# Reordering the ScalarE exponentials in the two edge phases and sharing the last phase's residual add between VectorE and GpSimd

A Trainium2 kernel in raw Bass, reviewed for correctness before it was run.

## The reference

~~~python
import numpy as np
import jax
import jax.numpy as jnp
def _softmax(x, axis=-1):
    return jax.nn.softmax(x, axis=axis)
def _gelu(x):
    return jax.nn.gelu(x, approximate=True)
def _silu(x):
    return jax.nn.silu(x)
def _sigmoid(x):
    return jax.nn.sigmoid(x)
def _layernorm(x, axis=-1, eps=1e-05):
    m = jnp.mean(x, axis=axis, keepdims=True)
    v = jnp.var(x, axis=axis, keepdims=True)
    return (x - m) / jnp.sqrt(v + eps)
def _scatter_add(tgt, idx, src, axis=0):
    return tgt.at[idx].add(src)
def _segment_sum(src, seg, n):
    return jax.ops.segment_sum(src, seg, n)
kernel_name = 'mk_gnn_resnorm_d4_gnn_r32_349134'
def setup_inputs(seed: int=0):
    np.random.seed(seed)
    _w = jnp.asarray
    def _rec_inputs():
        import jax
        import jax.numpy as jnp
        _gk = jax.random.key(seed)
        x = -0.0006008 + 1.001 * jax.random.normal(jax.random.fold_in(_gk, 1), (50000, 256), jnp.float32)
        src = jax.random.randint(jax.random.fold_in(_gk, 2), (25000,), 0, 50000, jnp.int32)
        dst = jax.random.randint(jax.random.fold_in(_gk, 3), (25000,), 0, 50000, jnp.int32)
        _o = jnp.argsort(dst, stable=True)
        src = src[_o]
        dst = dst[_o]
        edge_attr_256 = 2.93046e-05 + 1.00006 * jax.random.normal(jax.random.fold_in(_gk, 13), (25000, 256), jnp.float32)
        edge_attr_64 = 0.000189758 + 1.00013 * jax.random.normal(jax.random.fold_in(_gk, 14), (25000, 64), jnp.float32)
        return (x, src, dst, edge_attr_256, edge_attr_64)
    x, src, dst, edge_attr_256, edge_attr_64 = _rec_inputs()
    def _L0_gnn_setup():
        import jax, jax.numpy as jnp
        import numpy as np
        N, E, D = (10000, 10000, 256)
        BN_EPS = 1e-05
        key = jax.random.key(seed)
        ks = jax.random.split(key, 9)
        x = jax.random.normal(ks[0], (N, D), dtype=jnp.float32)
        edge_index = jax.random.randint(ks[1], (2, E), 0, N, dtype=jnp.int64)
        edge_embed = jax.random.normal(ks[2], (E, D), dtype=jnp.float32)
        s = 1.0 / np.sqrt(D)
        W1 = jax.random.uniform(ks[3], (D, D), jnp.float32, -s, s)
        b1 = jax.random.uniform(ks[4], (D,), jnp.float32, -s, s)
        gamma = jnp.ones((D,), jnp.float32)
        beta = jnp.zeros((D,), jnp.float32)
        W2 = jax.random.uniform(ks[5], (D, D), jnp.float32, -s, s)
        b2 = jax.random.uniform(ks[6], (D,), jnp.float32, -s, s)
        eps = jnp.zeros((1,), jnp.float32)
        return {'x': x, 'edge_index': edge_index, 'edge_embed': edge_embed, 'W1': W1, 'b1': b1, 'gamma': gamma, 'beta': beta, 'W2': W2, 'b2': b2, 'eps': eps}
    _L0_gnn_all = _L0_gnn_setup()
    _L0_gnn_in = {k: v for k, v in _L0_gnn_all.items() if k in ('W1', 'b1', 'gamma', 'beta', 'W2', 'b2', 'eps')}
    del _L0_gnn_all
    def _L1_gnn_setup():
        import jax, jax.numpy as jnp
        import numpy as np
        N_NODES = 50000
        N_EDGES = 25000
        NODE_IN = 256
        EDGE_OUT = 64
        GLOBAL_IN = 128
        NODE_OUT = 256
        HIDDEN = 512
        N_GRAPHS = 64
        key = jax.random.key(seed)
        ks = jax.random.split(key, 8)
        x = jax.random.normal(ks[0], (N_NODES, NODE_IN), dtype=jnp.float32)
        edge_index = jax.random.randint(ks[1], (2, N_EDGES), 0, N_NODES, dtype=jnp.int64)
        edge_attr = jax.random.normal(ks[2], (N_EDGES, EDGE_OUT), dtype=jnp.float32)
        u = jax.random.normal(ks[3], (N_GRAPHS, GLOBAL_IN), dtype=jnp.float32)
        batch = jnp.sort(jax.random.randint(ks[4], (N_NODES,), 0, N_GRAPHS, dtype=jnp.int64))
        in_dim = NODE_IN + EDGE_OUT + GLOBAL_IN
        b1s = 1.0 / np.sqrt(in_dim)
        b2s = 1.0 / np.sqrt(HIDDEN)
        W1 = jax.random.uniform(ks[5], (in_dim, HIDDEN), dtype=jnp.float32, minval=-b1s, maxval=b1s)
        b1 = jnp.zeros((HIDDEN,), dtype=jnp.float32)
        W2 = jax.random.uniform(ks[6], (HIDDEN, NODE_OUT), dtype=jnp.float32, minval=-b2s, maxval=b2s)
        b2 = jnp.zeros((NODE_OUT,), dtype=jnp.float32)
        return {'x': x, 'edge_index': edge_index, 'edge_attr': edge_attr, 'u': u, 'batch': batch, 'W1': W1, 'b1': b1, 'W2': W2, 'b2': b2}
    _L1_gnn_all = _L1_gnn_setup()
    _L1_gnn_in = {k: v for k, v in _L1_gnn_all.items() if k in ('u', 'W1', 'b1', 'W2', 'b2')}
    del _L1_gnn_all
    def _L2_gnn_setup():
        import jax, jax.numpy as jnp
        import numpy as np
        N, E, IN_DIM, H, D = (50000, 25000, 256, 8, 32)
        ALPHA = 0.2
        key = jax.random.key(seed)
        ks = jax.random.split(key, 6)
        feat = jax.random.normal(ks[0], (N, IN_DIM), dtype=jnp.float32)
        src = jax.random.randint(ks[1], (E,), 0, N, dtype=jnp.int32)
        dst = jax.random.randint(ks[2], (E,), 0, N, dtype=jnp.int32)
        W = jax.random.normal(ks[3], (IN_DIM, H * D), dtype=jnp.float32) * 0.05
        attn_l = jax.random.normal(ks[4], (H, D), dtype=jnp.float32)
        attn_r = jax.random.normal(ks[5], (H, D), dtype=jnp.float32)
        return {'feat': feat, 'src': src, 'dst': dst, 'W': W, 'attn_l': attn_l, 'attn_r': attn_r}
    _L2_gnn_all = _L2_gnn_setup()
    _L2_gnn_in = {k: v for k, v in _L2_gnn_all.items() if k in ('W', 'attn_l', 'attn_r')}
    del _L2_gnn_all
    def _L3_gnn_setup():
        import jax, jax.numpy as jnp
        import numpy as np
        N_NODES = 50000
        N_EDGES = 25000
        F_IN = 256
        HEADS = 4
        C_OUT = 64
        NEG_SLOPE = 0.2
        key = jax.random.key(seed)
        k0, k1, k2, k3, k4, k5 = jax.random.split(key, 6)
        x = jax.random.normal(k0, (N_NODES, F_IN), dtype=jnp.float32)
        edge_index = jax.random.randint(k1, (2, N_EDGES), 0, N_NODES, dtype=jnp.int64)
        s = 1.0 / np.sqrt(F_IN)
        W = jax.random.uniform(k2, (HEADS * C_OUT, F_IN), minval=-s, maxval=s, dtype=jnp.float32)
        att_src = jax.random.normal(k3, (HEADS, C_OUT), dtype=jnp.float32) * 0.1
        att_dst = jax.random.normal(k4, (HEADS, C_OUT), dtype=jnp.float32) * 0.1
        bias = jnp.zeros((HEADS * C_OUT,), dtype=jnp.float32)
        return {'x': x, 'edge_index': edge_index, 'W': W, 'att_src': att_src, 'att_dst': att_dst, 'bias': bias}
    _L3_gnn_all = _L3_gnn_setup()
    _L3_gnn_in = {k: v for k, v in _L3_gnn_all.items() if k in ('W', 'att_src', 'att_dst', 'bias')}
    del _L3_gnn_all
    return {'x': x, 'src': src, 'dst': dst, 'edge_attr_256': edge_attr_256, 'edge_attr_64': edge_attr_64, 'L0_gnn_W1': _L0_gnn_in['W1'], 'L0_gnn_b1': _L0_gnn_in['b1'], 'L0_gnn_gamma': _L0_gnn_in['gamma'], 'L0_gnn_beta': _L0_gnn_in['beta'], 'L0_gnn_W2': _L0_gnn_in['W2'], 'L0_gnn_b2': _L0_gnn_in['b2'], 'L0_gnn_eps': _L0_gnn_in['eps'], 'L1_gnn_u': _L1_gnn_in['u'], 'L1_gnn_W1': _L1_gnn_in['W1'], 'L1_gnn_b1': _L1_gnn_in['b1'], 'L1_gnn_W2': _L1_gnn_in['W2'], 'L1_gnn_b2': _L1_gnn_in['b2'], 'L2_gnn_W': _L2_gnn_in['W'], 'L2_gnn_attn_l': _L2_gnn_in['attn_l'], 'L2_gnn_attn_r': _L2_gnn_in['attn_r'], 'L3_gnn_W': _L3_gnn_in['W'], 'L3_gnn_att_src': _L3_gnn_in['att_src'], 'L3_gnn_att_dst': _L3_gnn_in['att_dst'], 'L3_gnn_bias': _L3_gnn_in['bias']}
def reference(x, src, dst, edge_attr_256, edge_attr_64, L0_gnn_W1, L0_gnn_b1, L0_gnn_gamma, L0_gnn_beta, L0_gnn_W2, L0_gnn_b2, L0_gnn_eps, L1_gnn_u, L1_gnn_W1, L1_gnn_b1, L1_gnn_W2, L1_gnn_b2, L2_gnn_W, L2_gnn_attn_l, L2_gnn_attn_r, L3_gnn_W, L3_gnn_att_src, L3_gnn_att_dst, L3_gnn_bias):
    import jax
    import jax.numpy as jnp
    def _L0_gnn_ref(x, edge_index, edge_embed, W1, b1, gamma, beta, W2, b2, eps):
        import jax, jax.numpy as jnp
        import numpy as np
        N, E, D = (10000, 10000, 256)
        BN_EPS = 1e-05
        row, col = (edge_index[0], edge_index[1])
        msg = x[col] * edge_embed
        agg = jax.ops.segment_sum(msg, row, num_segments=x.shape[0])
        h = (1.0 + eps) * x + agg
        h1 = h @ W1 + b1
        mean = jnp.mean(h1, axis=0)
        var = jnp.mean(jnp.square(h1 - mean), axis=0)
        h1 = (h1 - mean) * jax.lax.rsqrt(var + BN_EPS) * gamma + beta
        h1 = jax.nn.relu(h1)
        return h1 @ W2 + b2
    def _L1_gnn_ref(x, edge_index, edge_attr, u, batch, W1, b1, W2, b2):
        import jax, jax.numpy as jnp
        import numpy as np
        N_NODES = 50000
        N_EDGES = 25000
        NODE_IN = 256
        EDGE_OUT = 64
        GLOBAL_IN = 128
        NODE_OUT = 256
        HIDDEN = 512
        N_GRAPHS = 64
        n = x.shape[0]
        src = edge_index[0]
        sums = jax.ops.segment_sum(edge_attr, src, num_segments=n)
        counts = jax.ops.segment_sum(jnp.ones((edge_attr.shape[0],), edge_attr.dtype), src, num_segments=n)
        edge_attr_agg = sums / jnp.maximum(counts, 1.0)[:, None]
        u_expanded = u[batch]
        combined = jnp.concatenate([x, edge_attr_agg, u_expanded], axis=1)
        h = jax.nn.relu(combined @ W1 + b1)
        return h @ W2 + b2
    def _L2_gnn_ref(feat, src, dst, W, attn_l, attn_r):
        import jax, jax.numpy as jnp
        import numpy as np
        N, E, IN_DIM, H, D = (50000, 25000, 256, 8, 32)
        ALPHA = 0.2
        n = feat.shape[0]
        ft = (feat @ W).reshape(n, H, D)
        a1 = jnp.einsum('nhd,hd->nh', ft, attn_l)
        a2 = jnp.einsum('nhd,hd->nh', ft, attn_r)
        e = jax.nn.leaky_relu(a1[src] + a2[dst], negative_slope=ALPHA)
        m = jax.ops.segment_max(e, dst, num_segments=n)
        ex = jnp.exp(e - m[dst])
        s = jax.ops.segment_sum(ex, dst, num_segments=n)
        alpha = ex / s[dst]
        msg = ft[src] * alpha[:, :, None]
        out = jax.ops.segment_sum(msg, dst, num_segments=n)
        return jax.nn.elu(out.reshape(n, H * D))
    def _L3_gnn_ref(x, edge_index, W, att_src, att_dst, bias):
        import jax, jax.numpy as jnp
        import numpy as np
        N_NODES = 50000
        N_EDGES = 25000
        F_IN = 256
        HEADS = 4
        C_OUT = 64
        NEG_SLOPE = 0.2
        N = x.shape[0]
        H, C = att_src.shape
        loops = jnp.arange(N, dtype=edge_index.dtype)
        src = jnp.concatenate([edge_index[0], loops])
        dst = jnp.concatenate([edge_index[1], loops])
        h = (x @ W.T).reshape(N, H, C)
        a_s = jnp.einsum('nhc,hc->nh', h, att_src)
        a_d = jnp.einsum('nhc,hc->nh', h, att_dst)
        e = jax.nn.leaky_relu(a_s[src] + a_d[dst], NEG_SLOPE)
        m = jax.ops.segment_max(e, dst, num_segments=N)
        m = jnp.where(jnp.isfinite(m), m, 0.0)
        p = jnp.exp(e - m[dst])
        denom = jax.ops.segment_sum(p, dst, num_segments=N)
        alpha = p / (denom[dst] + 1e-16)
        msg = alpha[:, :, None] * h[src]
        out = jax.ops.segment_sum(msg, dst, num_segments=N)
        out = out.reshape(N, H * C) + bias
        out = jax.nn.elu(out) + x
        return out
    edge_index = jnp.stack([src, dst])
    batch0 = jnp.zeros((50000,), jnp.int32)
    x = _layernorm(x + _L0_gnn_ref(x, edge_index, edge_attr_256, L0_gnn_W1, L0_gnn_b1, L0_gnn_gamma, L0_gnn_beta, L0_gnn_W2, L0_gnn_b2, L0_gnn_eps), axis=-1)
    x = _layernorm(x + _L1_gnn_ref(x, edge_index, edge_attr_64, L1_gnn_u, batch0, L1_gnn_W1, L1_gnn_b1, L1_gnn_W2, L1_gnn_b2), axis=-1)
    x = _layernorm(x + _L2_gnn_ref(x, src, dst, L2_gnn_W, L2_gnn_attn_l, L2_gnn_attn_r), axis=-1)
    x = _layernorm(x + _L3_gnn_ref(x, edge_index, L3_gnn_W, L3_gnn_att_src, L3_gnn_att_dst, L3_gnn_bias), axis=-1)
    return x
_drawn_inputs = setup_inputs
def setup_inputs(seed=0):
    import zlib
    import numpy as np
    out = dict(_drawn_inputs(seed))
    spreads = {'L0_gnn_gamma': (1.0, 0.2),
     'L0_gnn_beta': (0.0, 0.1),
     'L1_gnn_b1': (0.0, 0.1),
     'L1_gnn_b2': (0.0, 0.1),
     'L3_gnn_bias': (0.0, 0.1)}
    factors = {'L0_gnn_b1': 8.0, 'L2_gnn_attn_r': 2.764, 'L3_gnn_att_src': 3.07, 'L3_gnn_att_dst': 7.865}
    for name, (base, spread) in spreads.items():
        noise = np.random.default_rng([zlib.crc32(name.encode()), seed]).standard_normal(out[name].shape)
        drawn = base * np.exp(spread * noise) if base else spread * noise
        out[name] = jnp.asarray(drawn.astype(out[name].dtype))
    for name, factor in factors.items():
        out[name] = (out[name] * factor).astype(out[name].dtype)
    return out
~~~

## The kernel before

This version passed the check below.

Parts that the change does not touch are left out, as marked.

~~~python
import numpy as np
import concourse.bass as bass
from concourse import mybir
from contextlib import ExitStack
class Step:
    def __init__(self, s, b, n):
        self.s, self.b, self.n = s, b, n
    def plus(self, d):
        t = self.b + d
        return Step(self.s + d, t % 2, self.n + t // 2)
    def known(self):
        return isinstance(self.s, int)
def run_steps(eng, total, body, start=0, peel=2, tail=2):
    first, last = (start + peel + 1) // 2, (start + total - tail) // 2
    for s in range(start, 2 * first):
        body(Step(s, s % 2, s // 2))
    with eng.Fori(first, last) as n:
        body(Step(2 * n, 0, n))
        body(Step(2 * n + 1, 1, n))
    for s in range(2 * last, start + total):
        body(Step(s, s % 2, s // 2))
def at(s):
# ... lines 23 to 37 left out
def run_beats(eng, total, body, period, peel=4, tail=4, start=0):
# ... lines 39 to 44 left out
    for s in range(period * last, start + total):
        body(beat(s, period))
class Signal:
    def __init__(self, sem, base=0):
        self.sem, self.base = sem, base
    def after(self, n):
        return Signal(self.sem, self.base + n)
def wait(eng, signal, value):
    if isinstance(value, int) and value <= 0:
        return
    if isinstance(signal, Signal):
        eng.wait_ge(signal.sem, signal.base + value)
    else:
        eng.wait_ge(signal, value)
def gnn_program(nc, x, src, dst, ea256, ea64,
# ... lines 60 to 63 left out
    ALU = mybir.AluOpType
    ACT = mybir.ActivationFunctionType
    AXX = mybir.AxisListType.X
    P = 128
    N, D = x.shape
    E, DE = ea64.shape
    HID = w1_1.shape[1]
    H2, H3 = al_2.shape[0], as_3.shape[0]
    FH = D // P
    KH = HID // P
    J = 4
    STEP = P * J
    BIG = 1.0e30
    LN_EPS = 1e-5
    SLOPE = 0.2
    NS = -(-N // STEP)
    NLAST = (N - (NS - 1) * STEP) // J
    ES = -(-E // STEP)
    ELAST = (E - (ES - 1) * STEP) // J
    assert (NS - 1) * STEP + NLAST * J == N and (ES - 1) * STEP + ELAST * J == E
    C = J * (-(-E // (P * J)))
    EFULL = E // C
    EREM = E - EFULL * C
    CS = C // J
    assert EFULL == P - 1 and EREM > 1
    TROWS = 3 * P * (-(-(N + J * P + 1) // (3 * P)))
    TW0 = D + DE + 4
    AW = 16
    TW = D + AW
    SC, MC = D, D + AW // 2
    tab0 = nc.dram_tensor("tab0", [TROWS, TW0], F32).ap()
    tab = nc.dram_tensor("tab", [N, TW], F32).ap()
    EP = P * C
    xd_d = nc.dram_tensor("xd_d", [EP, D], F32).ap()
    raw_d = nc.dram_tensor("raw_d", [EP, TW], F32).ap()
    xl_d = nc.dram_tensor("xl_d", [EP, D], F32).ap()
    fe_d = nc.dram_tensor("fe_d", [P * NS * J, 1], I32).ap()
    h1_d = nc.dram_tensor("h1_d", [NS, P, FH, STEP], F32).ap()
    x2_d = nc.dram_tensor("x2_d", [N, D], F32).ap()
    x3_d = nc.dram_tensor("x3_d", [N, D], F32).ap()
    WC = D + 2 * H3
# ... lines 105 to 113 left out
    with ctx:
        def sb(name, shape, dt=F32):
            return ctx.enter_context(nc.sbuf_tensor(name, shape, dt))
        def sem(name):
            return ctx.enter_context(nc.semaphore(name))
# ... lines 119 to 142 left out
        expo = sb("expo", [P, 2 * J])
        lneps = sb("lneps", [P, 2 * J])
        bnA = sb("bnA", [P, FH])
        bnB = sb("bnB", [P, FH])
        IDX = sb("IDX", [P, 4, C], I32)
# ... lines 148 to 154 left out
        NEG = sb("NEG", [P, CS, H2, J + 1])
        KEEP = sb("KEEP", [P, CS, H2, J + 1])
        FIRST = sb("FIRST", [P, C], I32)
        EID = sb("EID", [P, C], I32)
        FE = sb("FE", [P, NS * J], I32)
        CT = {L: sb(f"CT{L}", [P, P]) for L in (2, 3)}
# ... lines 161 to 164 left out
        ARENA = 32 * 1024
# ... lines 166 to 187 left out
        psum = ctx.enter_context(nc.psum_tensor("psum", [P, 8, 512], F32))
# ... lines 189 to 194 left out
        PHASES = []
# ... lines 196 to 204 left out
        NX, NC, NR, NGR, GRP = 3, 3, 19, 6, 6
        UNROLLED = NX * NC * ES
# ... lines 207 to 210 left out
        TRI = [j * (j + 1) // 2 * P for j in range(J + 1)]
# ... lines 212 to 227 left out
        NSLOT = NR + len(borrowed)
# ... lines 229 to 251 left out
        PADROW = N + J * P
        NFILL = TROWS // (3 * P)
        FILL = 12
# ... lines 255 to 338 left out
        def p1_gpsimd(pool):
# ... lines 340 to 361 left out
            pool.memset(expo[:, :], -0.5).then_inc(s_c["id"], 1)
            pool.memset(lneps[:, :], LN_EPS).then_inc(s_c["id"], 1)
            pool.wait_ge(q["idx"], 64)
            def gather(i):
# ... lines 366 to 523 left out
        HEAD = NS - 6
        NHEAD, NREST = HEAD * STEP, N - HEAD * STEP
        tA = take([FH, 1])
        p2_end = cursor[0]
        MEAN = 2 * FH + 6
        p2 = {k: sem(f"p2_{k}") for k in ("h", "tr", "hT", "mm", "h1", "st", "fin", "sq")}
        NB = 4
# ... lines 531 to 533 left out
        USES = [(NS + NB - 1 - b) // NB for b in range(NB)]
# ... lines 535 to 556 left out
        def p2_vector(v):
# ... lines 558 to 597 left out
            v.wait_ge(r["fin"], MEAN)
            v.tensor_scalar(tA, mvb[:, :, 1:2], LN_EPS, None, ALU.add).then_inc(r["fin"], 1)
            v.wait_ge(r["sq"], 1)
            v.tensor_tensor(out=bnA[:, :], in0=tA[:, :, 0], in1=colv[:, 1, :], op=ALU.mult).then_inc(r["fin"], 1)
# ... lines 602 to 666 left out
        class Norm:
            def __init__(self, sems):
                self.st = take([J, 6])
                self.mv = take([J, 2])
                self.ve = take([J])
                self.rs = take([J])
                self.hold = take([1])
                self.s = sems
            def stats(self, v, k, r):
                for j in range(J):
                    v.bn_stats(self.st[:, j, :], r[:, j, :]).then_inc(self.s["st"], 1)
                wait(v, self.s["ve"], k.s)
                v.wait_ge(self.s["st"], J * (k.s + 1))
                v.memset(self.hold, 0.0)
                for j in range(J):
                    v.bn_aggr(self.mv[:, j, :], self.st[:, j, :]).then_inc(self.s["mv"], 1)
            def rstd(self, pool, k):
                pool.wait_ge(self.s["mv"], J * (k.s + 1))
                pool.tensor_tensor(out=self.ve, in0=self.mv[:, :, 1], in1=lneps[:, 0:J], op=ALU.add).then_inc(self.s["ve"], 1)
                wait(pool, self.s["y"], J * k.s)
                pool.wait_ge(self.s["ve"], k.s + 1)
                pool.tensor_tensor(out=self.rs, in0=self.ve, in1=expo[:, 0:J], op=ALU.pow).then_inc(self.s["rs"], 1)
            def scale(self, v, k, r, y):
                v.wait_ge(self.s["rs"], k.s + 1)
# ... lines 691 to 707 left out
        lonec = take([2, J])
        lnA = Norm({k: sem(f"lnA_{k}") for k in ("st", "mv", "ve", "rs", "y")})
        lnB = Norm({k: sem(f"lnB_{k}") for k in ("st", "mv", "ve", "rs", "y")})
        p3 = {k: sem(f"p3_{k}") for k in ("y", "xb", "mmA", "rA", "mx", "rc", "em", "tr", "T", "hidw", "hidr",
                                          "x1b", "mmB", "rB")}
# ... lines 713 to 719 left out
        LATE = 8
# ... lines 721 to 726 left out
        BA, BT, BR, BB = 0, 2, 3, 6
        HB = (BR, BR + 1, BR + 2, BA + 1)
# ... lines 729 to 874 left out
        def p3_vector(v):
# ... lines 876 to 894 left out
            def second(k):
# ... lines 896 to 906 left out
                for j in range(J):
# ... lines 908 to 913 left out
                    elif j == 2:
                        v.wait_ge(lonely["lvar"], 3 * k.s + 2)
                        v.tensor_scalar(lonev[:, k.b, :], lone[:, 1, :], 0.25, 0.25 * LN_EPS, ALU.mult, ALU.add).then_inc(lonely["lvar"], 1)
                    v.tensor_scalar(x2[:, k.b, j, :], x1b[:, k.b, j, :], lnB.mv[:, j, 0:1], lnB.rs[:, j:j + 1],
                                    ALU.subtract, ALU.mult).then_inc(lnB.s["y"], 1)
# ... lines 919 to 992 left out
        NG = 4
        AHEAD = 3
        F0, NF = 2, 6
        NEGATE, QUARTER = -1.0, 0.25
# ... lines 997 to 1054 left out
        few = take([6])
        e2 = {k: Signal(sem(f"e2_{k}")) for k in
              ("tab", "rowd", "zero", "head", "hrow", "ev", "chain", "eL", "M", "d", "w", "s", "tail", "cf", "B", "A", "S", "xc",
               "mn", "ex", "u", "r", "nm", "end", "spread", "top", "wx", "wT", "old", "z", "wf", "new", "fix", "fixed")}
        e2.update(tr=Signal(p2["tr"], NS), mm=Signal(p2["mm"], FH * NS), st=Signal(lnA.s["st"], J * NS), mv=Signal(lnA.s["mv"], J * NS),
                  ve=Signal(lnA.s["ve"], NS), rs=Signal(lnA.s["rs"], NS), y=Signal(lnA.s["y"], J * NS))
        e2_gs = [Signal(e1_xg[b], 16 * J * sum(min(GRP, ES - GRP * h) for h in range(b, -(-ES // GRP), NGR))) for b in range(NG)]
        e2_gd = [Signal(n_x[b], 16 * USES[b]) for b in range(NG)]
        e2_xl = [Signal(n_t[b], 16 * USES[b]) for b in range(NG)]
        e2_rw = [Signal(n_w[b], 16 * USES[b]) for b in range(NG)]
        e2_sc = [Signal(s_xd[b], XD3[b]) for b in range(NG)]
        CHAIN = 6
        def turns(b):
# ... lines 1068 to 1095 left out
        def e2_gpsimd(pool):
# ... lines 1097 to 1104 left out
            def scatter(s, j):
                c = J * s + j
                wait(pool, e2["y"], c + 1)
                pool.indirect_dma_start(out=x3_d[:, :], out_offset=bass.IndirectOffsetOnAxis(ap=IDX[:, 2, c:c + 1], axis=0),
                                        in_=y2[:, s % NG, j, :], in_offset=None, bounds_check=N - 1, oob_is_err=False).then_inc(e2_sc[s % NG].sem, 16)
            def rstd(n, ve, neg, rs, nm, busy):
                wait(pool, e2["ve"], 2 * n + 2)
                wait(pool, e2["y"], busy)
                pool.tensor_tensor(out=rs, in0=ve, in1=expo[:, 0:ve.shape[1]], op=ALU.pow).then_inc(e2["rs"].sem, 1)
                wait(pool, e2["rs"], n + 1)
                pool.tensor_tensor(out=nm, in0=neg, in1=rs, op=ALU.mult).then_inc(e2["nm"].sem, 1)
# ... lines 1116 to 1186 left out
                pe.matmul(psum[:, F0 + 2, h * (D // H2):(h + 1) * (D // H2)], wT2[:, h, :], endrow2[:, h * (D // H2):(h + 1) * (D // H2)], start=True, stop=True)
            for h in range(H2):
                done = pe.matmul(psum[:, F0 + 3, h:h + 1], wT2[:, h, :], endrow2[:, SC2 + h:SC2 + h + 1], start=True, stop=True)
            done.then_inc(e2["spread"].sem, 1)
        def e2_scalar(act):
            def ev(s, j):
                wait(act, e2["tr"], J * s + j + 1)
                wait(act, e2["mm"], J * s + j - 1)
                act.activation(xT2[:, j % 2, :, :], psum[:, j % 2, :].rearrange("p (i n) -> p i n", n=P), ACT.Copy).then_inc(e2["ev"].sem, 1)
            def ex(s):
                wait(act, e2["d"], 2 * (s + 1))
                wait(act, e2["cf"], 3 * (s - 1))
                act.activation(ww2[:, 2 * (s % 2):2 * (s % 2) + 2, :, 1:J + 1], dd2, ACT.Exp).then_inc(e2["w"].sem, 1)
            def tail(s):
                wait(act, e2["s"], s + 1)
                wait(act, e2_rw[s % NG], 16 * (s // NG))
                act.activation(row2[:, s % NG, :, D:TW].rearrange("p j (t h) -> p t j h", t=2),
                               ms2[:, s % 2, :, :, 1:J + 1].rearrange("p t h j -> p t j h"), ACT.Copy).then_inc(e2["tail"].sem, 1)
            def relu_exp(n, rows, out, u):
                wait(act, e2["u"], u)
                act.activation(out, rows, ACT.Relu, scale=-1.0).then_inc(e2["mn"].sem, 1)
                wait(act, e2["mn"], n + 1)
                act.activation(out, out, ACT.Exp, scale=-1.0).then_inc(e2["ex"].sem, 1)
            def normed(s):
                wait(act, e2["nm"], s + 1)
                wait(act, e2_xl[s % NG], 16 * (s // NG))
                wait(act, e2_sc[s % NG], 16 * J * (s // NG))
                for j in range(J):
                    act.activation(y2[:, s % NG, j, :], rr2[:, s % 2, j, :], ACT.Identity, bias=nm2[:, s % 2, j:j + 1],
                                   scale=rs2[:, s % 2, j:j + 1]).then_inc(e2["y"].sem, 1)
            wait(act, e2["zero"], 5)
            for j in range(J):
                ev(0, j)
            for s in range(CS):
                ex(s)
                if s + 1 < CS:
                    for j in range(J):
                        ev(s + 1, j)
                if s > 0:
                    normed(s - 1)
                tail(s)
                wait(act, e2["S"], J * (s + 1))
                relu_exp(s, row2[:, s % NG, :, 0:D], un2, s)
            wait(act, e2["top"], 3)
            act.activation(zb2, zb2, ACT.Exp).then_inc(e2["wx"].sem, 1)
            normed(CS - 1)
            wait(act, e2["spread"], 2)
            act.activation(wT2, psum[:, F0:F0 + H2 // 4, :].rearrange("p a (h n) -> p (a h) n", n=P), ACT.Copy).then_inc(e2["wT"].sem, 1)
            wait(act, e2["z"], 2)
            act.activation(wf2, df2, ACT.Exp).then_inc(e2["wf"].sem, 1)
            wait(act, e2["new"], 9)
            relu_exp(CS, newrow2, fixy2, CS)
        TABS = 26
        def e2_vector(v):
            t = [0]
            def link(ins):
                t[0] += 1
                ins.then_inc(e2["tab"].sem, 1)
                wait(v, e2["tab"], t[0])
            for a in (row2[:, NG - 1, J - 1, :], adx2, ee2, ms2, ww2):
                v.memset(a, 0.0).then_inc(e2["zero"].sem, 1)
            wait(v, e2["rowd"], 1)
            link(v.tensor_scalar(pick, psum[:, 7, 0:P], dF[:, C - 1:C], None, ALU.is_equal))
            link(v.tensor_tensor(out=CT[3][:, :], in0=pick, in1=upper[:, :], op=ALU.mult))
            v.memset(gap2, 0.0).then_inc(e2["rowd"].sem, 1)
            link(v.tensor_reduce(few[:, 0:1], CT[3][:, :], AXX, ALU.max))
            link(v.tensor_scalar(CT[3][:, :], CT[3][:, :], -1.0, BIG, ALU.add, ALU.mult))
            link(v.tensor_tensor(out=few[:, 1:2], in0=dF[:, 0:1], in1=dF[:, C - 1:C], op=ALU.not_equal))
            link(v.tensor_tensor(out=few[:, 1:2], in0=few[:, 1:2], in1=firF[:, 0:1], op=ALU.max))
            link(v.tensor_tensor(out=few[:, 1:2], in0=few[:, 0:1], in1=few[:, 1:2], op=ALU.mult))
            link(v.scalar_tensor_tensor(out=few[:, 2:3], in0=dF[:, C - 1:C], scalar=trash, in1=few[:, 1:2], op0=ALU.subtract, op1=ALU.mult))
# ... lines 1258 to 1309 left out
            def settle(s):
                c, b = s % NG, s % 2
                wait(v, e2["ex"], s + 1)
                wait(v, e2["S"], J * (s + 1))
                wait(v, e2["y"], J * (s - 1))
# ... lines 1315 to 1322 left out
                wait(v, e2["st"], J * (s + 1))
                wait(v, e2["ve"], 2 * s)
                v.memset(gap2, 0.0)
                for j in range(J):
                    v.bn_aggr(mv2[:, j, :], st2[:, j, :]).then_inc(e2["mv"].sem, 1)
                wait(v, e2["mv"], J * (s + 1))
                wait(v, e2["nm"], s)
                v.tensor_scalar(ve2, mv2[:, :, 1], QUARTER, QUARTER * LN_EPS, ALU.mult, ALU.add).then_inc(e2["ve"].sem, 1)
                v.tensor_scalar(neg2, mv2[:, :, 0], NEGATE, None, ALU.mult).then_inc(e2["ve"].sem, 1)
            def sums_rows(s):
                b, c = s % 2, s % NG
# ... lines 1334 to 1405 left out
            v.tensor_tensor(out=newrow2, in0=newrow2, in1=tO2, op=ALU.add).then_inc(e2["new"].sem, 1)
            wait(v, e2["ex"], CS + 1)
            v.scalar_tensor_tensor(out=tO2, in0=fixy2, scalar=-1.0, in1=newrow2, op0=ALU.add, op1=ALU.max).then_inc(e2["new"].sem, 1)
            wait(v, e2["new"], 10)
# ... lines 1410 to 1416 left out
            wait(v, e2["nm"], CS)
            v.tensor_scalar(ve2[:, 0:1], mv2[:, 0, 1:2], QUARTER, QUARTER * LN_EPS, ALU.mult, ALU.add).then_inc(e2["ve"].sem, 1)
            v.tensor_scalar(neg2[:, 0:1], mv2[:, 0, 0:1], NEGATE, None, ALU.mult).then_inc(e2["ve"].sem, 1)
            wait(v, e2["nm"], CS + 1)
            v.tensor_scalar(fixy2, tO2, rs2[:, 0, 0:1], nm2[:, 0, 0:1], ALU.mult, ALU.add).then_inc(e2["fix"].sem, 1)
# ... lines 1422 to 1454 left out
        e3 = {k: e2[k].after(n) for k, n in done2.items()}
        e3.update({k: Signal(sem(f"e3_{k}")) for k in ("self", "ws", "om", "full")})
        e3_gs = [e2_gs[b].after(16 * J * turns(b)) for b in range(NG)]
        e3_gd = [e2_gd[b].after(16 * turns(b)) for b in range(NG)]
        e3_sc = [e2_sc[b].after(16 * J * turns(b)) for b in range(NG)]
        NXT, NTT = 8, 4
        l_x = [e2_rw[b].after(16 * turns(b)) for b in range(NG)] + [Signal(sem(f"l_x{b}")) for b in range(NXT - NG)]
        def e3_sync(sp):
            slots = xl_d.rearrange("(p c j) d -> c p j d", p=P, j=J)
            for s in range(CS):
# ... lines 1465 to 1467 left out
                else:
                    sp.dma_start(xd3[:, s % NG, :, :], slots[CS - 1 - s, :, :, :]).then_inc(e3_gd[s % NG].sem, 16)
            for s in range(NXT):
                l_rows(sp, beat(s, NXT))
        def e3_gpsimd(pool):
            pool.indirect_dma_start(out=xd3[:, 0, J - 1, :], out_offset=None, in_=x3_d[:, :],
# ... lines 1474 to 1504 left out
        def e3_tensor(pe):
# ... lines 1506 to 1533 left out
            HD = D // H3
            wait(pe, e3["end"], 3)
            for h in range(H3):
                done = pe.matmul(psum[:, 0, h * P:(h + 1) * P], endrow3[:, MC3 + h:MC3 + h + 1].to_broadcast([P, P]), ident[:, :],
                                 start=True, stop=True)
            done.then_inc(e3["spread"].sem, 1)
            wait(pe, e3["wx"], 1)
            for h in range(H3):
                done = pe.transpose(psum[:, F0, h * P:(h + 1) * P], zb3[:, h, :], ident[:, :])
            done.then_inc(e3["spread"].sem, 1)
            wait(pe, e3["wT"], 1)
            for h in range(H3):
                pe.matmul(psum[:, F0 + 2, h * HD:(h + 1) * HD], wT3[:, h, :], endrow3[:, h * HD:(h + 1) * HD], start=True, stop=True)
            for h in range(H3):
                pe.matmul(psum[:, F0 + 3, h:h + 1], wT3[:, h, :], endrow3[:, SC3 + h:SC3 + h + 1], start=True, stop=True)
            for h in range(H3):
                done = pe.matmul(psum[:, F0 + 2, D + h:D + h + 1], wT3[:, h, :], endrow3[:, WC3 + h:WC3 + h + 1], start=True, stop=True)
            done.then_inc(e3["spread"].sem, 1)
        def e3_scalar(act):
            def ev(s, i):
                wait(act, e3["tr"], J * s + i + 1)
                wait(act, e3["mm"], J * s + i - 1)
                act.activation(xT3[:, i % 2, :, :], psum[:, i % 2, :].rearrange("p (i n) -> p i n", n=P), ACT.Copy).then_inc(e3["ev"].sem, 1)
            def ex(s):
                wait(act, e3["d"], 3 * (s + 1))
                wait(act, e3["cf"], 3 * (s - 1))
                act.activation(ww3[:, s % 2, :, :, 1:J + 1], dd3, ACT.Exp).then_inc(e3["w"].sem, 1)
            def tail(s):
                wait(act, e3["om"], s + 1)
                wait(act, e3_sc[s % NG], 16 * J * (s // NG))
                act.activation(fin3[:, s % NG, :, D:D + 3 * H3].rearrange("p j (t h) -> p t j h", t=3),
                               ms3[:, s % 2, :, :, 1:J + 1].rearrange("p t h j -> p t j h"), ACT.Copy).then_inc(e3["tail"].sem, 1)
            wait(act, e3["zero"], 10)
            for i in range(J):
                ev(0, i)
            for s in range(CS):
                ex(s)
                if s + 1 < CS:
                    for i in range(J):
                        ev(s + 1, i)
                tail(s)
            wait(act, e3["top"], 3)
            act.activation(zb3, zb3, ACT.Exp).then_inc(e3["wx"].sem, 1)
            wait(act, e3["spread"], 2)
            act.activation(wT3, psum[:, F0, :].rearrange("p (h n) -> p h n", n=P), ACT.Copy).then_inc(e3["wT"].sem, 1)
            wait(act, e3["z"], 2)
            act.activation(wf3, df3, ACT.Exp).then_inc(e3["wf"].sem, 1)
        def e3_vector(v):
            for a in (row3[:, 1, J - 1, :], adx3, ee3, ms3, ww3, ws3, cf3, om3, fin3[:, 0:NG // 2, :, D:TW], fin3[:, NG // 2:NG, :, D:TW]):
                v.memset(a, 0.0).then_inc(e3["zero"].sem, 1)
            wait(v, e3["zero"], 10)
            def chain(s):
                b, g = s % 2, CS - 1 - s
                tops = ms3[:, b, 1, :, :]
                for h in range(2):
                    wait(v, e3["mm"], J * s + 2 * h + 2)
                    v.scalar_tensor_tensor(out=adx3[:, b, :, cols(h)], in0=KEEP3[:, g, :, cols(h)], scalar=0.5,
                                           in1=byhead(psum[:, pair(s, h), D + H3:D + 2 * H3]), op0=ALU.is_lt, op1=ALU.mult).then_inc(e3["chain"].sem, 1)
                v.tensor_copy(adx3[:, b, :, 0], adx3[:, 1 - b, :, J]).then_inc(e3["chain"].sem, 1)
                v.tensor_copy(ee3[:, b, :, 0], ms3[:, 1 - b, 1, :, J]).then_inc(e3["chain"].sem, 1)
                wait(v, e3["s"], s - 1)
                v.tensor_copy(ws3[:, b, :, 0], ms3[:, 1 - b, 0, :, J]).then_inc(e3["chain"].sem, 1)
                wait(v, e3["om"], s - 1)
                v.tensor_copy(om3[:, b, :, 0], ms3[:, 1 - b, 2, :, J]).then_inc(e3["chain"].sem, 1)
                wait(v, e3["chain"], 7 * s + 3)
                scan(v, adx3[:, b, :, :], KEEP3[:, g, :, :], adx3[:, b, :, :], ALU.mult, ALU.add).then_inc(e3["chain"].sem, 1)
                for h in range(2):
                    v.tensor_copy(es3[:, :, 2 * h:2 * h + 2], byhead(psum[:, pair(s, h), D + 2 * H3:D + 3 * H3])).then_inc(e3["self"].sem, 1)
                wait(v, e3["chain"], 7 * s + 7)
                for h in range(2):
                    v.tensor_tensor(out=l13[:, :, 2 * h:2 * h + 2], in0=byhead(psum[:, pair(s, h), D:D + H3]), in1=adx3[:, b, :, cols(h)], op=ALU.add).then_inc(e3["eL"].sem, 1)
                wait(v, e3["self"], 4 * s + 2)
                v.scalar_tensor_tensor(out=es3, in0=es3, scalar=SLOPE, in1=es3, op0=ALU.mult, op1=ALU.max).then_inc(e3["self"].sem, 1)
# ... lines 1607 to 1698 left out
            wait(v, e3["new"], 5)
            v.reciprocal(sn3, sn3).then_inc(e3["new"].sem, 1)
            wait(v, e3["new"], 6)
            v.tensor_tensor(out=wf3, in0=wf3, in1=sn3.rearrange("p (a h) -> p a h", a=1).to_broadcast([P, 2, H3]), op=ALU.mult).then_inc(e3["new"].sem, 1)
            wait(v, e3["new"], 7)
            v.tensor_tensor(out=split(newrow3[:, 0:D], H3), in0=split(psum[:, F0 + 2, 0:D], H3), in1=heads(wf3[:, 0, :], H3), op=ALU.mult).then_inc(e3["new"].sem, 1)
            v.tensor_tensor(out=newrow3[:, WC3:WC3 + H3], in0=psum[:, F0 + 2, D:D + H3], in1=wf3[:, 0, :], op=ALU.mult).then_inc(e3["new"].sem, 1)
            v.tensor_tensor(out=split(tO3[:, 0:D], H3), in0=split(oldrow3[:, 0:D], H3), in1=heads(wf3[:, 1, :], H3), op=ALU.mult).then_inc(e3["new"].sem, 1)
            v.tensor_tensor(out=tO3[:, WC3:WC3 + H3], in0=oldrow3[:, WC3:WC3 + H3], in1=wf3[:, 1, :], op=ALU.mult).then_inc(e3["new"].sem, 1)
            wait(v, e3["new"], 11)
            v.tensor_tensor(out=newrow3[:, 0:D], in0=newrow3[:, 0:D], in1=tO3[:, 0:D], op=ALU.add).then_inc(e3["new"].sem, 1)
            wait(v, e3["new"], 12)
            v.tensor_tensor(out=newrow3[:, WC3:WC3 + H3], in0=newrow3[:, WC3:WC3 + H3], in1=tO3[:, WC3:WC3 + H3], op=ALU.add).then_inc(e3["fix"].sem, 1)
        fresh()
        HD3 = D // H3
        PER = 8
        l_tt = take([NTT, J, TW])
        l_pr = take([2, J, D])
        l_sum = take([2, J, D])
        l_ex = take([4, J, D])
        l_y = take([4, J, D])
        l_xT = take([2, FH, STEP])
        l_st = take([J, 6])
        l_mv = take([J, 2])
        l_ve = take([J])
        l_neg = take([2, J])
        l_rs = take([2, J])
        l_nm = take([2, J])
        l_gap = take([1])
        cursor[0] = max(cursor[0], e3_end)
        l_xt = take([NXT, J, D])
        lp = dict(tr=e3["tr"].after(J * CS), mm=e3["mm"].after(J * CS), xT=e3["ev"].after(J * CS), mn=e2["mn"].after(CS + 1), ex=e2["ex"].after(CS + 1),
                  u=e2["u"].after(CS), r=e2["r"].after(CS), st=e2["st"].after(J * CS), mv=e2["mv"].after(J * CS), ve=e2["ve"].after(2 * CS + 2),
                  rs=e2["rs"].after(CS + 1), nm=e2["nm"].after(CS + 1), y=e2["y"].after(J * CS))
        lp.update({k: Signal(sem(f"l_{k}")) for k in ("pr", "t")})
        l_t = [e3_gd[b].after(16 * turns(b)) for b in range(NG)]
        l_w = [e2_xl[b].after(16 * turns(b)) for b in range(NG)]
        def l_rows(sp, k):
            b = k.slot(NXT)
            wait(sp, lp["r"], k.s - NXT + 1)
            a, n = node_view(x3_d, k)
            sp.dma_start(l_xt[0:n, b, :, :], a).then_inc(l_x[b].sem, 16)
        def l_sync(sp):
            def tables(k):
                b = k.slot(NTT)
                wait(sp, lp["t"], k.s - NTT + 1)
                a, n = node_view(tab, k)
                sp.dma_start(l_tt[0:n, b, :, :], a).then_inc(l_t[b].sem, 16)
            for s in range(NTT):
                tables(beat(s, PER))
            def body(k):
                if live(k.plus(NTT), NS):
                    tables(k.plus(NTT))
                if not (k.known() and k.s == 0) and live(k.plus(NXT - 1), NS):
                    l_rows(sp, k.plus(NXT - 1))
            run_beats(sp, NS, body, PER, tail=NXT)
            for b in range(4):
                wait(sp, l_w[b], 16 * ((NS + 3 - b) // 4))
        def l_tensor(pe):
            def tr(k):
                c = (0, 6)[k.slot(2)]
                wait(pe, l_x[k.slot(NXT)], 16 * (k.turn(NXT) + 1))
                wait(pe, lp["xT"], FH * (k.s - 1))
                for f in range(FH):
                    for j in range(J):
                        done = pe.transpose(psum[:, c + f, j * P:(j + 1) * P], l_xt[:, k.slot(NXT), j, f * P:(f + 1) * P], ident[:, :])
                done.then_inc(lp["tr"].sem, 1)
            def mm(k):
                c = 2 + 2 * k.slot(2)
                wait(pe, lp["xT"], FH * (k.s + 1))
                wait(pe, lp["pr"], k.s - 1)
                for j in range(J):
                    for f in range(FH):
                        done = pe.matmul(psum[:, c + j // 2, (j % 2) * D:(j % 2 + 1) * D], l_xT[:, k.slot(2), f, j * P:(j + 1) * P], Wg[3][:, f, 0:D],
                                         start=(f == 0), stop=(f == FH - 1))
# ... lines 1774 to 1781 left out
        def l_scalar(act):
# ... lines 1783 to 1788 left out
            def relu_exp(k):
                b = k.slot(4)
                wait(act, lp["t"], k.s + 1)
                wait(act, lp["y"], J * (k.s - 3))
                act.activation(l_ex[:, b, :, :], l_sum[:, k.slot(2), :, :], ACT.Relu, scale=-1.0).then_inc(lp["mn"].sem, 1)
                wait(act, lp["mn"], k.s + 1)
                act.activation(l_ex[:, b, :, :], l_ex[:, b, :, :], ACT.Exp, scale=-1.0).then_inc(lp["ex"].sem, 1)
            def normed(k):
                b = k.slot(4)
                wait(act, lp["nm"], k.s + 1)
                wait(act, l_w[b], 16 * k.turn(4))
                for j in range(J):
                    act.activation(l_y[:, b, j, :], l_ex[:, b, j, :], ACT.Identity, bias=l_nm[:, k.slot(2), j:j + 1],
                                   scale=l_rs[:, k.slot(2), j:j + 1]).then_inc(lp["y"].sem, 1)
            def store(k):
                b = k.slot(4)
                wait(act, lp["y"], J * (k.s + 1))
                a, n = node_view(out, k)
                act.dma_start(a, l_y[0:n, b, :, :]).then_inc(l_w[b].sem, 16)
            evac(beat(0, PER))
            evac(beat(1, PER))
            def body(k):
                relu_exp(k)
                if live(k.plus(2), NS):
                    evac(k.plus(2))
                if not (k.known() and k.s < 3):
                    store(k.plus(-3))
                if not (k.known() and k.s < 2):
                    normed(k.plus(-2))
            run_beats(act, NS, body, PER, peel=PER)
            for s in range(NS - 2, NS):
                store(beat(s - 1, PER))
                normed(beat(s, PER))
            store(beat(NS - 1, PER))
        def l_gpsimd(pool):
            def total(k):
                b = k.slot(2)
                wait(pool, lp["pr"], k.s + 1)
                wait(pool, lp["u"], k.s - 1)
                pool.tensor_tensor(out=l_sum[:, b, :, :], in0=l_pr[:, b, :, :], in1=l_tt[:, k.slot(NTT), :, 0:D], op=ALU.add).then_inc(lp["t"].sem, 1)
            def residual(k):
                b = k.slot(4)
                wait(pool, lp["u"], k.s + 1)
                pool.tensor_tensor(out=l_ex[:, b, :, :], in0=l_ex[:, b, :, :], in1=l_xt[:, k.slot(NXT), :, :], op=ALU.add).then_inc(lp["r"].sem, 1)
            def rstd(k):
                b = k.slot(2)
                wait(pool, lp["ve"], 2 * k.s + 2)
                wait(pool, lp["y"], J * (k.s - 1))
                pool.tensor_tensor(out=l_rs[:, b, :], in0=l_ve, in1=expo[:, 0:J], op=ALU.pow).then_inc(lp["rs"].sem, 1)
                wait(pool, lp["rs"], k.s + 1)
                pool.tensor_tensor(out=l_nm[:, b, :], in0=l_neg[:, b, :], in1=l_rs[:, b, :], op=ALU.mult).then_inc(lp["nm"].sem, 1)
            def body(k):
                total(k)
                if not (k.known() and k.s < 1):
                    residual(k.plus(-1))
                if not (k.known() and k.s < 2):
                    rstd(k.plus(-2))
            run_beats(pool, NS, body, PER, peel=PER)
            residual(beat(NS - 1, PER))
            rstd(beat(NS - 2, PER))
            rstd(beat(NS - 1, PER))
        def l_vector(v):
            def weighted(k):
                b, c = k.slot(2), 2 + 2 * k.slot(2)
                wait(v, lp["mm"], k.s + 1)
                wait(v, l_t[k.slot(NTT)], 16 * (k.turn(NTT) + 1))
                wait(v, lp["t"], k.s - 1)
                v.tensor_tensor(out=l_pr[:, b, :, :].rearrange("p j (h c) -> p j h c", h=H3),
                                in0=psum[:, c:c + 2, :].rearrange("p a (j h c) -> p (a j) h c", j=2, h=H3),
                                in1=l_tt[:, k.slot(NTT), :, WC3:WC3 + H3].rearrange("p j (h a) -> p j h a", a=1).to_broadcast([P, J, H3, HD3]),
                                op=ALU.mult).then_inc(lp["pr"].sem, 1)
            def unit(k):
                wait(v, lp["ex"], k.s + 1)
                v.scalar_tensor_tensor(out=l_ex[:, k.slot(4), :, :], in0=l_ex[:, k.slot(4), :, :], scalar=-1.0, in1=l_sum[:, k.slot(2), :, :],
                                       op0=ALU.add, op1=ALU.max).then_inc(lp["u"].sem, 1)
            def stats(k):
                wait(v, lp["r"], k.s + 1)
                wait(v, lp["mv"], J * k.s)
                for j in range(J):
                    v.bn_stats(l_st[:, j, :], l_ex[:, k.slot(4), j, :]).then_inc(lp["st"].sem, 1)
                wait(v, lp["st"], J * (k.s + 1))
                v.memset(l_gap, 0.0)
                for j in range(J):
                    v.bn_aggr(l_mv[:, j, :], l_st[:, j, :]).then_inc(lp["mv"].sem, 1)
                wait(v, lp["mv"], J * (k.s + 1))
                wait(v, lp["rs"], k.s)
                v.tensor_scalar(l_ve, l_mv[:, :, 1], LN_EPS, None, ALU.add).then_inc(lp["ve"].sem, 1)
                wait(v, lp["nm"], k.s - 1)
                v.tensor_scalar(l_neg[:, k.slot(2), :], l_mv[:, :, 0], -1.0, None, ALU.mult).then_inc(lp["ve"].sem, 1)
            def body(k):
                weighted(k)
                if not (k.known() and k.s < 1):
                    unit(k.plus(-1))
                if not (k.known() and k.s < 2):
                    stats(k.plus(-2))
            run_beats(v, NS, body, PER, peel=PER)
            unit(beat(NS - 1, PER))
            stats(beat(NS - 2, PER))
            stats(beat(NS - 1, PER))
        PHASES.append((e2_sync, e2_scalar, e2_gpsimd, e2_vector, e2_tensor))
        PHASES.append((e3_sync, e3_scalar, e3_gpsimd, e3_vector, e3_tensor))
        PHASES.append((l_sync, l_scalar, l_gpsimd, l_vector, l_tensor))
        def everything(eng, which):
            for n, phase in enumerate(PHASES):
                phase[which](eng)
                barrier(eng, n + 1, which)
        @block.sync
        def _(sp):
            everything(sp, 0)
        @block.scalar
        def _(act):
            everything(act, 1)
        @block.gpsimd
        def _(pool):
            everything(pool, 2)
        @block.vector
        def _(v):
            everything(v, 3)
        @block.tensor
        def _(pe):
            everything(pe, 4)
_INS = ["x", "src", "dst", "edge_attr_256", "edge_attr_64",
# ... lines 1911 to 1914 left out
def kernel(**inputs):
# ... lines 1916 to 1921 left out
    for name in _INS:
        a = np.ascontiguousarray(inputs[name])
        arrays[f"in_{name}"] = a
        args.append(nc.dram_tensor(f"in_{name}", a.shape, mb.dt.from_np(a.dtype), kind="ExternalInput").ap())
    out = nc.dram_tensor("out_x", inputs["x"].shape, mb.dt.float32, kind="ExternalOutput").ap()
# ... lines 1927 to 1930 left out
~~~

## The change

The change evens out engine load in the attention phases and the final normalisation phase. In `e2_scalar` and `e3_scalar`, `ex(s)` now sits between the second and third PSUM evacuations of the next step, so TensorE is fed sooner while VectorE prepares the exponent's input. In the last phase VectorE adds the first half of the residual rows and GpSimd the second half, tracked by a new semaphore `half`. The epsilon add in `stats` becomes a `tensor_tensor` against the constant tile `lneps`.

~~~diff
--- before.py
+++ after.py
@@ -1217,11 +1217,12 @@
             wait(act, e2["zero"], 5)
             for j in range(J):
                 ev(0, j)
             for s in range(CS):
-                ex(s)
-                if s + 1 < CS:
-                    for j in range(J):
+                for j in range(J):
+                    if j == J // 2:
+                        ex(s)
+                    if s + 1 < CS:
                         ev(s + 1, j)
                 if s > 0:
                     normed(s - 1)
                 tail(s)
@@ -1566,11 +1567,12 @@
             wait(act, e3["zero"], 10)
             for i in range(J):
                 ev(0, i)
             for s in range(CS):
-                ex(s)
-                if s + 1 < CS:
-                    for i in range(J):
+                for i in range(J):
+                    if i == J // 2:
+                        ex(s)
+                    if s + 1 < CS:
                         ev(s + 1, i)
                 tail(s)
             wait(act, e3["top"], 3)
             act.activation(zb3, zb3, ACT.Exp).then_inc(e3["wx"].sem, 1)
@@ -1729,14 +1731,15 @@
         l_xt = take([NXT, J, D])
         lp = dict(tr=e3["tr"].after(J * CS), mm=e3["mm"].after(J * CS), xT=e3["ev"].after(J * CS), mn=e2["mn"].after(CS + 1), ex=e2["ex"].after(CS + 1),
                   u=e2["u"].after(CS), r=e2["r"].after(CS), st=e2["st"].after(J * CS), mv=e2["mv"].after(J * CS), ve=e2["ve"].after(2 * CS + 2),
                   rs=e2["rs"].after(CS + 1), nm=e2["nm"].after(CS + 1), y=e2["y"].after(J * CS))
-        lp.update({k: Signal(sem(f"l_{k}")) for k in ("pr", "t")})
+        lp.update({k: Signal(sem(f"l_{k}")) for k in ("pr", "t", "half")})
         l_t = [e3_gd[b].after(16 * turns(b)) for b in range(NG)]
         l_w = [e2_xl[b].after(16 * turns(b)) for b in range(NG)]
         def l_rows(sp, k):
             b = k.slot(NXT)
             wait(sp, lp["r"], k.s - NXT + 1)
+            wait(sp, lp["half"], k.s - NXT + 1)
             a, n = node_view(x3_d, k)
             sp.dma_start(l_xt[0:n, b, :, :], a).then_inc(l_x[b].sem, 16)
         def l_sync(sp):
             def tables(k):
@@ -1828,9 +1831,9 @@
                 pool.tensor_tensor(out=l_sum[:, b, :, :], in0=l_pr[:, b, :, :], in1=l_tt[:, k.slot(NTT), :, 0:D], op=ALU.add).then_inc(lp["t"].sem, 1)
             def residual(k):
                 b = k.slot(4)
                 wait(pool, lp["u"], k.s + 1)
-                pool.tensor_tensor(out=l_ex[:, b, :, :], in0=l_ex[:, b, :, :], in1=l_xt[:, k.slot(NXT), :, :], op=ALU.add).then_inc(lp["r"].sem, 1)
+                pool.tensor_tensor(out=l_ex[:, b, J // 2:J, :], in0=l_ex[:, b, J // 2:J, :], in1=l_xt[:, k.slot(NXT), J // 2:J, :], op=ALU.add).then_inc(lp["r"].sem, 1)
             def rstd(k):
                 b = k.slot(2)
                 wait(pool, lp["ve"], 2 * k.s + 2)
                 wait(pool, lp["y"], J * (k.s - 1))
@@ -1860,9 +1863,13 @@
             def unit(k):
                 wait(v, lp["ex"], k.s + 1)
                 v.scalar_tensor_tensor(out=l_ex[:, k.slot(4), :, :], in0=l_ex[:, k.slot(4), :, :], scalar=-1.0, in1=l_sum[:, k.slot(2), :, :],
                                        op0=ALU.add, op1=ALU.max).then_inc(lp["u"].sem, 1)
+                wait(v, lp["u"], k.s + 1)
+                v.tensor_tensor(out=l_ex[:, k.slot(4), 0:J // 2, :], in0=l_ex[:, k.slot(4), 0:J // 2, :], in1=l_xt[:, k.slot(NXT), 0:J // 2, :],
+                                op=ALU.add).then_inc(lp["half"].sem, 1)
             def stats(k):
+                wait(v, lp["half"], k.s + 1)
                 wait(v, lp["r"], k.s + 1)
                 wait(v, lp["mv"], J * k.s)
                 for j in range(J):
                     v.bn_stats(l_st[:, j, :], l_ex[:, k.slot(4), j, :]).then_inc(lp["st"].sem, 1)
@@ -1871,9 +1878,9 @@
                 for j in range(J):
                     v.bn_aggr(l_mv[:, j, :], l_st[:, j, :]).then_inc(lp["mv"].sem, 1)
                 wait(v, lp["mv"], J * (k.s + 1))
                 wait(v, lp["rs"], k.s)
-                v.tensor_scalar(l_ve, l_mv[:, :, 1], LN_EPS, None, ALU.add).then_inc(lp["ve"].sem, 1)
+                v.tensor_tensor(out=l_ve, in0=l_mv[:, :, 1], in1=lneps[:, 0:J], op=ALU.add).then_inc(lp["ve"].sem, 1)
                 wait(v, lp["nm"], k.s - 1)
                 v.tensor_scalar(l_neg[:, k.slot(2), :], l_mv[:, :, 0], -1.0, None, ALU.mult).then_inc(lp["ve"].sem, 1)
             def body(k):
                 weighted(k)
~~~

## The check

The check is the build for the chip, then a run in the instruction-level simulator with its race detector on. The run must end, and the outputs must be finite and agree with the reference within bounds. The ways it can end:

A. it passes
B. a data race: two accesses to the same memory (SBUF, PSUM or DRAM) that nothing orders, a PSUM bank conflict among them
C. a semaphore race: a wait that different increments can meet, or an increment or clear that is not ordered with a wait and can change what the wait sees
D. deadlock or hang: instructions wait on each other for ever, whether the build finds the cycle, the simulator stops, or the run times out
E. NaN or inf turns up in an output or on the way
F. wrong values: finite, but they differ from the reference by more than the check allows
G. a read of memory that was never written or still holds another tile's data, or an access out of bounds
H. the build refuses the kernel: no space, an operand or instruction that the hardware rules do not allow, or a check of the builder such as low-precision accumulation
I. the chip stops the program with an error

## The review, before the run

**Moved exponential: deadlock.** ScalarE now runs `ev(s+1,0)`, `ev(s+1,1)`, `ex(s)`, `ev(s+1,2)`, `ev(s+1,3)`. The new danger is that one of the first two evacuations needs `ex(s)`.
- Their waits on `mm` are 4s+3 and 4s+4, so at most matmul 4s+3, the last of step s. The input of `ex(s)` is built from all four matmuls of step s, so `ex(s)` needed that matmul already.
- With `NF = 6` result banks, matmul 4s+3 reuses the bank of 4s-3, in step s-1. That bank's release depends on `ex(s-1)`, which is still earlier.
- Their `tr` waits reach transpose 4s+5. That needs the bank freed by `ev(s,3)`, already issued, and the rows of step s+1. `NG = 4` and `AHEAD = 3` put those loads about three steps ahead. The issuing loops are left out, so this rests on the constants.
- At s = CS-1 the inner loop still reaches `j == J // 2`, so `ex` runs exactly once per step and the `w` totals hold.

**Moved exponential: races.**
- `ev` overwrites `xT2` or `xT3` slot j%2 only after the matmul two places back, by its own `mm` wait. It never leaned on `ex`.
- Matmuls (s+1,0) and (s+1,1) no longer imply that `ex(s)` is done. The shown e3 `chain` needs only those two for its first half, which writes `adx3`, and ScalarE does not read `adx3`.
- The scan, and so the next `dd3` write, follows the wait for all four matmuls. That still implies `ev(s+1,3)` and hence `ex(s)`. The e2 counterpart is partly unseen but its scan also spans all J columns.
- Bank reuse by (s+1,0) and (s+1,1) must be ordered after the bank's release. Matmuls (s,2) and (s,3) reuse step s-1 banks without help from `ex(s)`, so an explicit release wait must exist for them.

**Split residual: `l_ex`.**
- `unit` writes the whole tile and increments `u`. VectorE waits `u >= k.s+1` before touching rows 0:2; GpSimd waits for the same value before rows 2:4. The writes are disjoint and cover J = 4.
- `stats` waits on both `half` and `r` at k.s+1, so `bn_stats` sees all rows.
- `normed` follows through `ve`, `rs` and `nm`. `relu_exp` reuses a slot after `y >= J*(k.s-3)`, meaning `normed` of k-4 is done.

**Split residual: `l_xt`.**
- VectorE does not wait directly on `l_x`. The load is still ordered before it: DMA, PE `tr`, `ev`, `mm`, then the `mm` wait in `weighted(k)`.
- For reuse, `l_rows` waits on both `r` and `half` at k.s-7. Called for k+7, it asks for k.s of each, which means step k-1, the slot's previous user.
- The eight early calls in e3 have values -7 to 0 and are skipped, so they cannot stall on `half`.
- The last tile loads 84 partitions; slot 97 % 8 = 1 was filled fully by step 89, so the rest is stale but initialised.

**Cycle check, last phase.** `half(k-1)` runs in VectorE body k after `weighted(k)`. Rows for k were issued in sync body k-7 and tables in body k-4. `stats(k-2)` needs `r(k-2)`, from GpSimd body k-1. No engine waits on its own future. `half` has one incrementing engine and ends at NS = 98.

**Epsilon.** `lneps` is its own SBUF tensor, not arena space, and is filled by `pool.memset(lneps[:, :], LN_EPS)` in the first phase. GpSimd already uses it in `Norm.rstd`, and phase barriers precede the new read. `l_mv[:, :, 1]`, `lneps[:, 0:J]` and `l_ve` are all [128, 4] fp32, and the value is unchanged.

**Resources.** One more semaphore is taken. The kernel reuses many through `Signal.after`; the Trainium skill's main page gives 256 per core, and the visible lists stay well under that. Some declarations are hidden.

**Least trust.** The early `ev(s+1,0..1)` against unseen load and PE order in e2 and e3.

A 88%, B 3%, C 1%, D 4%, E 0.5%, F 1%, G 0.5%, H 1.5%, I 0.5%.
Forecast: A.

## The result

The version passed the check. It also gave the right result on a Trainium2 chip.

## An earlier try

An earlier version of this change failed with a semaphore race:

~~~text
SemaphoreRace: DVE (I-25475) increments semaphore 220:e2_r from 51 to 52 and is not ordered after SP (I-1196)'s wait for it >= 51, which can be met by Pool (I-13807) (incremented it to 51) and also by this update: on hardware the wait may pass after either.
~~~

From that version to this one:

~~~diff
--- before.py
+++ after.py
@@ -1726,24 +1726,25 @@
         l_neg = take([2, J])
         l_rs = take([2, J])
         l_nm = take([2, J])
         l_gap = take([1])
         cursor[0] = max(cursor[0], e3_end)
         l_xt = take([NXT, J, D])
         lp = dict(tr=e3["tr"].after(J * CS), mm=e3["mm"].after(J * CS), xT=e3["ev"].after(J * CS), mn=e2["mn"].after(CS + 1), ex=e2["ex"].after(CS + 1),
                   u=e2["u"].after(CS), r=e2["r"].after(CS), st=e2["st"].after(J * CS), mv=e2["mv"].after(J * CS), ve=e2["ve"].after(2 * CS + 2),
                   rs=e2["rs"].after(CS + 1), nm=e2["nm"].after(CS + 1), y=e2["y"].after(J * CS))
-        lp.update({k: Signal(sem(f"l_{k}")) for k in ("pr", "t")})
+        lp.update({k: Signal(sem(f"l_{k}")) for k in ("pr", "t", "half")})
         l_t = [e3_gd[b].after(16 * turns(b)) for b in range(NG)]
         l_w = [e2_xl[b].after(16 * turns(b)) for b in range(NG)]
         def l_rows(sp, k):
             b = k.slot(NXT)
-            wait(sp, lp["r"], 2 * (k.s - NXT + 1))
+            wait(sp, lp["r"], k.s - NXT + 1)
+            wait(sp, lp["half"], k.s - NXT + 1)
             a, n = node_view(x3_d, k)
             sp.dma_start(l_xt[0:n, b, :, :], a).then_inc(l_x[b].sem, 16)
         def l_sync(sp):
             def tables(k):
                 b = k.slot(NTT)
                 wait(sp, lp["t"], k.s - NTT + 1)
                 a, n = node_view(tab, k)
                 sp.dma_start(l_tt[0:n, b, :, :], a).then_inc(l_t[b].sem, 16)
             for s in range(NTT):
@@ -1859,21 +1860,22 @@
                                 in0=psum[:, c:c + 2, :].rearrange("p a (j h c) -> p (a j) h c", j=2, h=H3),
                                 in1=l_tt[:, k.slot(NTT), :, WC3:WC3 + H3].rearrange("p j (h a) -> p j h a", a=1).to_broadcast([P, J, H3, HD3]),
                                 op=ALU.mult).then_inc(lp["pr"].sem, 1)
             def unit(k):
                 wait(v, lp["ex"], k.s + 1)
                 v.scalar_tensor_tensor(out=l_ex[:, k.slot(4), :, :], in0=l_ex[:, k.slot(4), :, :], scalar=-1.0, in1=l_sum[:, k.slot(2), :, :],
                                        op0=ALU.add, op1=ALU.max).then_inc(lp["u"].sem, 1)
                 wait(v, lp["u"], k.s + 1)
                 v.tensor_tensor(out=l_ex[:, k.slot(4), 0:J // 2, :], in0=l_ex[:, k.slot(4), 0:J // 2, :], in1=l_xt[:, k.slot(NXT), 0:J // 2, :],
-                                op=ALU.add).then_inc(lp["r"].sem, 1)
+                                op=ALU.add).then_inc(lp["half"].sem, 1)
             def stats(k):
-                wait(v, lp["r"], 2 * k.s + 2)
+                wait(v, lp["half"], k.s + 1)
+                wait(v, lp["r"], k.s + 1)
                 wait(v, lp["mv"], J * k.s)
                 for j in range(J):
                     v.bn_stats(l_st[:, j, :], l_ex[:, k.slot(4), j, :]).then_inc(lp["st"].sem, 1)
                 wait(v, lp["st"], J * (k.s + 1))
                 v.memset(l_gap, 0.0)
                 for j in range(J):
                     v.bn_aggr(l_mv[:, j, :], l_st[:, j, :]).then_inc(lp["mv"].sem, 1)
                 wait(v, lp["mv"], J * (k.s + 1))
                 wait(v, lp["rs"], k.s)
~~~

## Which parts matter

Each of these was run through the same check:

- the change without its part at lines 1832 to 1832 (from `pool.tensor_tensor(out=l_ex[:, b, :, :], in0=l_ex[:, b, :, :], in1=l_x`) of the kernel before: failed with a data race ("RaceCondition: Single-core race (core 0) / READ(arena) without proper synchronization with prior op WRITE(arena) which is DVE instruction #9026, but this READ is only synchronized with DVE instructions through #9025. / Prior Instruction I-25469 : DVE TensorTensor wait:S[e2_u]>=50 out=[dt.float32@arena_set+8448:[[32768, 128], [1, 512]]] in=[dt.float32@arena_set+8448:[[32768, 128], [1, 512]], dt.float32@arena_set+19388:[[32768, 128], [1, 512]]] op=AluOpType.add  update:S[l_half]++1")
- the change without its part at lines 1864 to 1875 (from `def stats(k):`) of the kernel before: deadlocked ("DeadlockException: Deadlock detected! / simulate(): machine quiescent with 5 timeline(s) still parked — deadlock: /   core 0 I-1197: parked on SemWait { wait: SyncWait { sync_type: semaphore, id: 243, ant_name: Some("l_half"), wait_mode: sem_ge_imm, wait_value: Some(1), wait_reg: None }, receive_overhead_ns: 0 }")

## Why

The check and the chip run show that the whole change gave the right result. The earlier try and the two runs with a part left out bear on how the split residual must be ordered. No run isolates the moved exponentials or the `lneps` add.

**One semaphore per engine.** CS = 49, so the base of `lp["r"]` is 49. In the earlier try both VectorE and GpSimd incremented `r`, and `l_rows` waited for `2 * (k.s - NXT + 1)`. For tile 8 that is 2, or 51 absolute, the value in the error.

The intended two increments are both halves of tile 0. However, GpSimd's body 1 runs `total(1)` before `residual(0)`, and VectorE's add for tile 1 needs `total(1)` but not `residual(0)`. So VectorE's adds for tiles 0 and 1 can make the count 2 while GpSimd still has to read slot 0.

`stats(0)` had the same weakness, worked out here rather than reported. VectorE's body 2 runs `unit(1)` before `stats(0)`, so its own two increments could meet `2 * k.s + 2`. The final version leaves `r` to GpSimd and gives VectorE `half`. Each wait then counts one engine's in-order increments.

**Disjoint rows.** After `u >= k.s+1`, VectorE adds rows `0:J // 2` and GpSimd adds rows `J // 2:J`. Neither waits for the other, so the slices alone keep them apart. With GpSimd's old full-tile add restored, the check failed with a data race. The prior write named there is a VectorE `TensorTensor` with `wait:S[e2_u]>=50`; 50 is 49 + 1, so it is tile 0's half add. The read was synchronised only through the instruction before it.

**Same-engine order.** `unit` writes `l_ex`, then waits on its own `u` before reading it again. `stats` waits on `half` before `bn_stats`. Omitting either wait alone was not run.

**Reuse of `l_xt`.** `l_rows` for tile k+7 waits for k on both `r` and `half`, which covers tile k-1, the slot's previous user. Both waits are needed, since neither add orders the other. Dropping only the `half` wait in `l_rows` was not run.

The increments must exist as well. In VectorE's body 1, `unit(0)` follows `weighted(1)` and carries the first `half` increment. In SyncE's body 1, `l_rows` for tile 8 waits for `half >= 1`. With the VectorE part removed nothing holds that increment, and the run stopped with I-1197 parked on `l_half`, wait value 1.

**First read of `l_xt` by VectorE.** There is no direct wait on `l_x`. The chain is load, `tr`, evacuation, matmul, then the `mm` wait in `weighted(k)`, which VectorE issues before `unit(k)`.

**Moved exponentials.** `ev(s + 1, 0)` and `ev(s + 1, 1)` wait for 4s+3 and 4s+4 matmuls, so for none beyond step s. In e3, the second half of `chain` for step s+1 waits for all four matmuls of that step. These need `ev(s + 1, 3)`, which follows `ex(s)` on ScalarE, and within `chain` only `adx3` is written before that wait. Since `ex(s)` stands outside `if s + 1 < CS`, it also runs for the last step; nesting it inside would lose that `w` increment (not run). The e2 counterpart and the PE order rest on lines left out and on the pass.

**Epsilon.** `lneps` holds `LN_EPS`, filled in the first phase, so the sum is the same.

## On a chip

The version gave the right result on a Trainium2 chip, so correctness is confirmed for that run; whether the new balance is faster is shown by nothing here. The SBUF page of the Trainium skill says a VectorE instruction with two SBUF inputs contends with a GpSimd instruction that reads SBUF, so where the two half adds meet, the second to issue may be blocked until the first finishes.

## The review in hindsight

The forecast was right. The deciding steps were the split-residual checks: disjoint rows after `u`, `stats` waiting on both semaphores, and `l_rows` asking for k of each, which covers tile k-1. The runs with a part left out bear out the rows and the need for the `half` increments.

The remark "`half` has one incrementing engine" names the property the earlier try lacked, but it stands as an aside and is never stated for `r`. There the earlier try failed: with VectorE adding to `r` as well, tile 1's half could stand in for GpSimd's half of tile 0. Spelling out that `r` is still incremented only by GpSimd in this phase would have closed the semaphore question for `r`.

The least trust went to the moved evacuations. They passed, but no separate run tested them.

## What to carry to other kernels

When one engine's work is split over two, give each engine its own semaphore and let every consumer wait on both, directly or through a chain of waits as `normed` does through `ve`, `rs` and `nm`. A doubled count on a shared semaphore can be met by the faster engine's next trip, as the earlier try showed. Check that the two engines' slices are disjoint, because a wait both share orders neither against the other. A new wait also needs its increments: with the incrementing part removed, the run deadlocked.
